# A change to a kernel

A Trainium2 kernel in Tile for eight cores. Each change is traced through the code before it is run; then its result is given, and at the end why.

## The inputs

From the reference program:

~~~python
kernel_name = 'mk_seq_preln_d1_jaxref_r4_826e3a'
_drawn_inputs = setup_float32
def setup_float32(seed: int=0):
    np.random.seed(seed)
    _w = jnp.asarray
    def _L0_attn_setup():
        import jax, jax.numpy as jnp
        import numpy as np
        import math
        B, N, E, D = (4, 2048, 256, 64)
        key = jax.random.key(0)
        kx, kq, kk, kv, ko = jax.random.split(key, 5)
        x = jax.random.normal(kx, (B, N, E), dtype=jnp.float32)
        wq = jnp.sign(jax.random.normal(kq, (D, E), dtype=jnp.float32)) / math.sqrt(E)
        wk = jnp.sign(jax.random.normal(kk, (D, E), dtype=jnp.float32)) / math.sqrt(E)
        wv = jnp.sign(jax.random.normal(kv, (D, E), dtype=jnp.float32)) / math.sqrt(E)
        wo = jnp.sign(jax.random.normal(ko, (E, D), dtype=jnp.float32)) / math.sqrt(D)
        return {'x': x, 'wq': wq, 'wk': wk, 'wv': wv, 'wo': wo}
    _L0_attn_in = _L0_attn_setup()
    def _L0_ffn_setup():
        import jax, jax.numpy as jnp
        import numpy as np
        import math
        BETA = 0.9
        THRESHOLD = 1.0
        NUM_STEPS = 5
        ALPHA = 2.0
        @jax.custom_vjp
        def spike_fn(u):
            return (u > 0).astype(u.dtype)
        def _spike_fwd(u):
            return (spike_fn(u), u)
        def _spike_bwd(u, g):
            s = jnp.pi / 2.0 * ALPHA * u
            return (g * (ALPHA / 2.0) / (1.0 + s * s),)
        spike_fn.defvjp(_spike_fwd, _spike_bwd)
        key = jax.random.key(0)
        k1, k2, k3 = jax.random.split(key, 3)
        n_embd = 256
        x = jax.random.normal(k1, (4, 512, n_embd), dtype=jnp.float32)
        W_fc = jax.random.normal(k2, (4 * n_embd, n_embd), dtype=jnp.float32) / math.sqrt(n_embd)
        W_proj = jax.random.normal(k3, (n_embd, 4 * n_embd), dtype=jnp.float32) / math.sqrt(4 * n_embd)
        return {'x': x, 'W_fc': W_fc, 'W_proj': W_proj}
    _L0_ffn_in = _L0_ffn_setup()
    _d = {'L0_attn_x': _L0_attn_in['x'], 'L0_attn_wq': _L0_attn_in['wq'], 'L0_attn_wk': _L0_attn_in['wk'], 'L0_attn_wv': _L0_attn_in['wv'], 'L0_attn_wo': _L0_attn_in['wo'], 'L0_ffn_W_fc': _L0_ffn_in['W_fc'], 'L0_ffn_W_proj': _L0_ffn_in['W_proj']}
    _x0 = _d['L0_attn_x']
    _d['L0_attn_x'] = jax.random.normal(jax.random.fold_in(jax.random.key(0), 1), (8, 1024, 256), dtype=_x0.dtype)
    del _x0
    return _d
def setup_float32(seed=0):
    import zlib
    import numpy as np
    out = dict(_drawn_inputs(seed))
    spreads = {}
    factors = {}
    for name, (base, spread) in spreads.items():
        noise = np.random.default_rng([zlib.crc32(name.encode()), seed]).standard_normal(out[name].shape)
        drawn = base * np.exp(spread * noise) if base else spread * noise
        out[name] = jnp.asarray(drawn.astype(out[name].dtype))
    for name, factor in factors.items():
        out[name] = (out[name] * factor).astype(out[name].dtype)
    return out
def setup_inputs():
    return {k: jnp.asarray(v).astype(jnp.bfloat16) for k, v in setup_float32(0).items()}
~~~

## The kernel

This version passes the check below.

~~~python
import math
from contextlib import ExitStack
import concourse.tile as tile
from concourse import mybir
from concourse.bass_types import dram_disjoint_views
from concourse.libnrt import logical_to_physical_core_id
from concourse.masks import make_identity
from concourse.replica_groups import PhysicalAddress, get_dma_mask_from_physical
BF = mybir.dt.bfloat16
F32 = mybir.dt.float32
ALU = mybir.AluOpType
ACT = mybir.ActivationFunctionType
AX = mybir.AxisListType
ENG = mybir.EngineType
N_TOK = 1024
E = 256
D = 64
F = 1024
NT = 8
NCH = 4
EPS = 1e-5
ROUNDS = [(j * E, E) for j in range(NT)]
def spike_thresholds():
    s = sum(0.9**i for i in range(5))
    need = [1.0, 1.0 + 0.9, 1.0 + 0.81 + 1.0, 1.0 + 0.81 + 0.9 + 1.0, 1.0 + 0.729 + 0.81 + 0.9 + 1.0]
    return [v / s for v in need]
def input_shard_spec():
    return {"L0_attn_x": (("core_a", "core_b", "hbm"), None, None)}
def flat(ap):
    return ap.rearrange("p a b -> p (a b)")
def kernel(tc: tile.TileContext, ins: dict, outs: list) -> None:
    nc = tc.nc
    x, out = ins["L0_attn_x"], outs[0]
    xv = x[0].rearrange("(p j) e -> p j e", j=NT)
    views = dram_disjoint_views(out[:, :, :], len(ROUNDS))
    thr = spike_thresholds()
    with (
        tc.sbuf_pool(name="w", bufs=1) as wp,
        tc.sbuf_pool(name="work", bufs=2) as wk,
        tc.psum_pool(name="pu", bufs=2) as pu,
        tc.psum_pool(name="px", bufs=2) as px,
        tc.psum_pool(name="py", bufs=2) as py,
    ):
        recv = [wp.tile([128, 8, n], BF, name=f"recv{r}") for r, (_, n) in enumerate(ROUNDS)]
        x_sb = wp.tile([128, NT, E], BF, name="x")
        wkv_n = wp.tile([128, E], BF, name="wkv_n")
        wq_n = wp.tile([64, E], BF, name="wq_n")
        wo_n = wp.tile([128, 2, D], BF, name="wo_n")
        wfc_n = wp.tile([128, 8, E], BF, name="wfc_n")
        wpj_n = wp.tile([128, 2, F], BF, name="wpj_n")
        ident = wp.tile([128, 128], BF, name="ident")
        warm = wp.tile([128, 512], BF, name="warm")
        wkvT = wp.tile([128, 2, 129], BF, name="wkvT")
        wqT = wp.tile([128, 2, D], BF, name="wqT")
        woT = wp.tile([64, E], BF, name="woT")
        wom = wp.tile([64, 1], BF, name="wom")
        wkv_c = wp.tile([128, E], BF, name="wkv_c")
        wq_c = wp.tile([64, E], BF, name="wq_c")
        junk = wp.tile([128, E], BF, name="junk")
        sm = wp.tile([128, 4], F32, name="sm")
        one = wp.tile([128, 1], F32, name="one")
        xT = wp.tile([128, 2, N_TOK], BF, name="xT")
        ss1 = wp.tile([128, NT], F32, name="ss1")
        junk2 = wp.tile([128, E], BF, name="junk2")
        msq = wp.tile([128, NT], F32, name="msq")
        dev = wp.tile([128, NT], F32, name="dev")
        r2 = wp.tile([128, NT], F32, name="r2")
        r1 = wp.tile([128, NT], F32, name="r1")
        k_sb = wp.tile([128, NT, D], BF, name="k_sb")
        v_sb = wp.tile([128, NT, D], BF, name="v_sb")
        q_sb = wp.tile([128, NT, D + 1], BF, name="q_sb")
        qT = wp.tile([65, N_TOK], BF, name="qT")
        eT = wp.tile([64, D], BF, name="eT")
        u_raw = wp.tile([65, E], BF, name="u_raw")
        u_cen = wp.tile([65, E], BF, name="u_cen")
        u_mean = wp.tile([65, 1], BF, name="u_mean")
        um = wp.tile([64, 1], F32, name="um")
        negm2 = wp.tile([128, NT], F32, name="negm2")
        wfcT = wp.tile([128, 8, 2, 128], BF, name="wfcT")
        wpjT = wp.tile([128, 8, E], BF, name="wpjT")
        x1T = [wp.tile([128, 2, 256], BF, name=f"x1T{c}") for c in range(NCH)]
        x1f = [wp.tile([128, 2, E], BF, name=f"x1f{c}") for c in range(NCH)]
        ss2 = wp.tile([128, NT], F32, name="ss2")
        rr = wp.tile([128, NT], F32, name="rr")
        def bank(pool):
            return pool.tile([128, 1024 if pool is pu else 512], F32, name="bank_" + pool.name)
        with tc.manual_schedule(engines={ENG.PE, ENG.Activation, ENG.DVE, ENG.Pool}), ExitStack() as stack:
            nc.sync.dma_start(out=x_sb[:, 0:4, :], in_=xv[:, 0:4, :])
            nc.sync.dma_start(out=wkv_n[0:64, :], in_=ins["L0_attn_wk"][:, :])
            nc.sync.dma_start(out=wkv_n[64:128, :], in_=ins["L0_attn_wv"][:, :])
            nc.sync.dma_start(out=x_sb[:, 4:8, :], in_=xv[:, 4:8, :])
            nc.sync.dma_start(out=wq_n[:], in_=ins["L0_attn_wq"][:, :])
            nc.sync.dma_start(out=wo_n[:], in_=ins["L0_attn_wo"].rearrange("(c p) d -> p c d", p=128))
            nc.sync.dma_start(out=wfc_n[:], in_=ins["L0_ffn_W_fc"].rearrange("(j p) e -> p j e", p=128))
            nc.sync.dma_start(out=wpj_n[:], in_=ins["L0_ffn_W_proj"].rearrange("(c p) f -> p c f", p=128))
            make_identity(nc, ident[:])
            nc.vector.memset(warm[:], 0.0)
            nc.vector.memset(one[:], 1.0)
            nc.scalar.activation(sm[:, 3:4], one[:], ACT.Sqrt)
            nc.vector.memset(wkvT[:, :, 128:129], -1.0 / E)
            nc.vector.memset(u_raw[64:65, :], 0.0)
            nc.vector.memset(u_cen[64:65, :], 1.0)
            nc.vector.memset(u_mean[64:65, :], 1.0)
            collective = tc.collective(
                replica_groups=[list(range(8))], shared_outs=[t[:] for t in recv], sems=len(ROUNDS) + 1
            )
            cc = stack.enter_context(collective)
            def fill(ap, n):
                for _ in range(n):
                    nc.tensor.matmul(ap, warm[:, 0:128], warm[:], start=True, stop=True)
            xps = {}
            kv = {}
            def x_transpose(c):
                xps[c] = bank(px)
                if c == 0:
                    fill(xps[c][:], 5)
                ps = xps[c][:].bitcast(BF)
                for i in range(2):
                    for k in range(2):
                        o = (k * 2 + i) * 128
                        nc.tensor.transpose(ps[:, o : o + 128], x_sb[:, 2 * c + i, k * 128 : (k + 1) * 128], ident[:])
            def x_evac(c):
                s = slice(c * 256, (c + 1) * 256)
                src = xps[c][:].bitcast(BF)[:, 0:512].rearrange("p (k t) -> p k t", k=2)
                nc.vector.tensor_copy(xT[:, :, s], src)
            def x_square(j):
                if j in (6, 7):
                    nc.vector.tensor_tensor_reduce(
                        junk2[:], x_sb[:, j, :], x_sb[:, j, :], 1.0, 0.0, ALU.mult, ALU.add, ss1[:, j : j + 1]
                    )
                else:
                    nc.scalar.activation(junk[:], x_sb[:, j, :], ACT.Square, accum_out=ss1[:, j : j + 1])
            def project(c):
                h, o = c // 2, (c % 2) * 2
                if o == 0:
                    kv[h] = bank(pu)
                for i in range(2):
                    j = 2 * c + i
                    b = (o + i) * 256
                    for k in range(2):
                        nc.tensor.matmul(
                            kv[h][:, b : b + 129], xT[:, k, j * 128 : (j + 1) * 128], wkvT[:, k, :], start=(k == 0), stop=(k == 1)
                        )
            def half_view(h):
                return kv[h][:].rearrange("p (i n) -> p i n", i=4), slice(4 * h, 4 * h + 4)
            def half_stats(h):
                v, s = half_view(h)
                nc.scalar.activation(msq[:, s], v[:, :, 128], ACT.Square, scale=16.0)
                nc.vector.scalar_tensor_tensor(
                    dev[:, s], ss1[:, s], E * EPS, msq[:, s], op0=ALU.add, op1=ALU.subtract
                )
                nc.vector.reciprocal(r2[:, s], dev[:, s])
            def half_k(h):
                v, s = half_view(h)
                nc.scalar.copy(k_sb[:, s, :], v[:, :, 0:D])
                nc.scalar.copy(q_sb[:, s, D], v[:, :, 128])
            def half_v(h):
                v, s = half_view(h)
                nc.vector.tensor_tensor(
                    v_sb[:, s, :], v[:, :, D : 2 * D], r2[:, s].unsqueeze(2).to_broadcast([128, 4, D]), op=ALU.mult
                )
            def half_r(h):
                s = slice(4 * h, 4 * h + 4)
                nc.scalar.activation(r1[:, s], r2[:, s], ACT.Sqrt)
            wps = bank(py)
            wpb = wps[:].bitcast(BF)
            x_transpose(0)
            x_transpose(1)
            for j in range(4):
                x_square(j)
            nc.scalar.activation(junk[0:64, :], wq_n[:], ACT.Copy, accum_out=sm[0:64, 1:2])
            x_square(4)
            x_square(5)
            nc.gpsimd.tensor_scalar(wq_c[:], wq_n[:], float(E), sm[0:64, 1:2], op0=ALU.mult, op1=ALU.subtract)
            nc.vector.tensor_scalar(junk2[:], wkv_n[:], 1.0, 0.0, op0=ALU.mult, op1=ALU.add, accum_out=sm[:, 0:1])
            x_evac(0)
            nc.vector.tensor_scalar(wkv_c[:], wkv_n[:], float(E), sm[:, 0:1], op0=ALU.mult, op1=ALU.subtract)
            x_evac(1)
            for k in range(2):
                nc.tensor.transpose(wpb[:, k * 128 : (k + 1) * 128], wkv_c[:, k * 128 : (k + 1) * 128], ident[:])
            x_square(6)
            nc.vector.tensor_copy(wkvT[:, :, 0:128], wpb[:, 0:256].rearrange("p (k n) -> p k n", k=2))
            x_transpose(2)
            project(0)
            x_transpose(3)
            x_evac(2)
            x_square(7)
            x_evac(3)
            project(1)
            half_stats(0)
            half_k(0)
            project(2)
            project(3)
            half_v(0)
            for k in range(2):
                nc.tensor.transpose(wpb[0:64, 512 + k * 128 : 512 + (k + 1) * 128], wo_n[:, k, :], ident[:])
            for k in range(2):
                nc.tensor.transpose(wpb[:, 256 + k * 64 : 256 + (k + 1) * 64], wq_c[:, k * 128 : (k + 1) * 128], ident[0:64, 0:64])
            half_stats(1)
            half_k(1)
            half_v(1)
            nc.vector.tensor_copy(flat(wqT[:]), wpb[:, 256:384])
            half_r(0)
            nc.scalar.activation(woT[:], wpb[0:64, 512:768], ACT.Copy, accum_out=sm[0:64, 2:3])
            nc.gpsimd.tensor_scalar(wom[:], sm[0:64, 2:3], -1.0 / E, None, op0=ALU.mult)
            half_r(1)
            wfps = bank(pu)[:].bitcast(BF)
            def wfc_transpose(f):
                for k in range(2):
                    o = (f * 2 + k) * 128
                    nc.tensor.transpose(wfps[:, o : o + 128], wfc_n[:, f, k * 128 : (k + 1) * 128], ident[:])
            def wfc_evac(f, n, copy):
                copy(wfcT[:, f : f + n].rearrange("p a b c -> p (a b c)"), wfps[:, f * 256 : (f + n) * 256])
            for f in range(4):
                wfc_transpose(f)
            qps = bank(px)
            eu = bank(px)
            for j in range(4):
                nc.tensor.matmul(eu[0:64, 0:64], v_sb[:, j, :], k_sb[:, j, :], start=(j == 0), stop=False)
            for j in range(4, NT):
                nc.tensor.matmul(eu[0:64, 0:64], v_sb[:, j, :], k_sb[:, j, :], start=False, stop=(j == NT - 1))
            for j in range(NT):
                for k in range(2):
                    nc.tensor.matmul(
                        qps[:, j * D : (j + 1) * D], xT[:, k, j * 128 : (j + 1) * 128], wqT[:, k, :], start=(k == 0), stop=(k == 1)
                    )
            def q_scale(h):
                s = slice(4 * h, 4 * h + 4)
                nc.vector.tensor_tensor(
                    q_sb[:, s, 0:D],
                    qps[:, h * 256 : (h + 1) * 256].rearrange("p (i d) -> p i d", i=4),
                    r1[:, s].unsqueeze(2).to_broadcast([128, 4, D]),
                    op=ALU.mult,
                )
            qtp = bank(py)[:].bitcast(BF)
            def q_transpose(j):
                nc.tensor.transpose(qtp[0:65, j * 128 : (j + 1) * 128], q_sb[:, j, :], ident[:])
            def q_evac(j, n):
                nc.scalar.copy(qT[:, j * 128 : (j + n) * 128], qtp[0:65, j * 128 : (j + n) * 128])
            def wpj_transpose(g):
                ps = bank(py)[:].bitcast(BF)
                for i in range(4):
                    for k in range(2):
                        f = 4 * g + i
                        o = (i * 2 + k) * 128
                        nc.tensor.transpose(ps[:, o : o + 128], wpj_n[:, k, f * 128 : (f + 1) * 128], ident[:])
                return ps
            nc.scalar.activation(eT[:], eu[0:64, 0:64], ACT.Copy, scale=math.sqrt(3.0 / D) * 2.0**-12)
            q_scale(0)
            nc.tensor.matmul(eu[0:64, 64 : 64 + E], eT[:], woT[:], start=True, stop=True)
            nc.tensor.matmul(eu[0:64, 320:321], eT[:], wom[:], start=True, stop=True)
            wfc_evac(0, 2, nc.scalar.copy)
            for j in range(4):
                q_transpose(j)
            nc.vector.tensor_scalar(u_cen[0:64, 0:128], eu[0:64, 64:192], eu[0:64, 320:321], None, op0=ALU.add)
            q_scale(1)
            nc.scalar.copy(um[0:64, :], eu[0:64, 320:321])
            q_evac(0, 2)
            nc.scalar.activation(u_cen[0:64, 128:256], eu[0:64, 192:320], ACT.Identity, bias=um[0:64, :])
            for f in range(4, 8):
                wfc_transpose(f)
            wfc_evac(2, 2, nc.scalar.copy)
            xa = {}
            us = {}
            hs = {}
            ys = {}
            yb = {}
            mk = {}
            def attn_t(c):
                xa[c] = [bank(px), None]
                for k in range(2):
                    nc.tensor.matmul(
                        xa[c][0][:, k * 256 : (k + 1) * 256],
                        u_cen[:, k * 128 : (k + 1) * 128],
                        qT[:, c * 256 : (c + 1) * 256],
                        start=True,
                        stop=True,
                    )
            def attn_n(c):
                xa[c][1] = bank(px)
                for i in range(2):
                    j = 2 * c + i
                    nc.tensor.matmul(
                        xa[c][1][:, i * 256 : (i + 1) * 256],
                        qT[:, j * 128 : (j + 1) * 128],
                        u_raw[:],
                        start=True,
                        stop=True,
                    )
            def attn(c):
                attn_t(c)
                attn_n(c)
            def x1_transposed(c):
                a = xa[c][0]
                step = 1 if c == 0 else 2
                for k in range(0, 2, step):
                    nc.vector.tensor_tensor(
                        x1T[c][:, k : k + step, :],
                        a[:, k * 256 : (k + step) * 256].rearrange("p (k t) -> p k t", k=step),
                        xT[:, k : k + step, c * 256 : (c + 1) * 256],
                        op=ALU.add,
                    )
            ats = {}
            def attn_evac(c):
                ats[c] = wk.tile([128, 512], F32, name="at")
                nc.scalar.copy(ats[c][:], xa[c][1][:])
            def resid(c):
                nc.gpsimd.tensor_tensor(flat(x1f[c][:]), ats[c][:], flat(x_sb[:, 2 * c : 2 * c + 2, :]), op=ALU.add)
            def stats2(j):
                c, i = j // 2, j % 2
                nc.scalar.activation(
                    junk[:], x1f[c][:, i, :], ACT.Square, bias=negm2[:, j : j + 1], accum_out=ss2[:, j : j + 1]
                )
            def rr2(c):
                s = slice(2 * c, 2 * c + 2)
                nc.vector.tensor_scalar(rr[:, s], ss2[:, s], 1.0 / E, EPS, op0=ALU.mult, op1=ALU.add)
                nc.vector.reciprocal(rr[:, s], rr[:, s])
            def ffn1(c, g, pieces=1):
                if g == 0:
                    hs[c] = wk.tile([128, 8, 256], BF, name="hs")
                u = bank(pu)
                def mm(k, i):
                    nc.tensor.matmul(
                        u[:, i * 256 : (i + 1) * 256],
                        wfcT[:, 4 * g + i, k, :],
                        x1T[c][:, k, :],
                        start=(k == 0 and i % 2 == 0),
                        stop=(k == 1 and i % 2 == 1),
                    )
                if c == 0 and g == 0:
                    for k in range(2):
                        for i in range(4):
                            mm(k, i)
                else:
                    for h in range(2):
                        for k in range(2):
                            for i in range(2):
                                mm(k, 2 * h + i)
                ru = wk.tile([128, 1024], BF, name="ru")
                w = 1024 // pieces
                for p in range(pieces):
                    nc.scalar.activation(ru[:, p * w : (p + 1) * w], u[:, p * w : (p + 1) * w], ACT.Relu)
                return ru
            def square(c, g, ru, pieces=1):
                h = flat(hs[c][:, 4 * g : 4 * g + 4, :])
                w = 1024 // pieces
                for p in range(pieces):
                    s = slice(p * w, (p + 1) * w)
                    nc.vector.tensor_tensor(h[:, s], ru[:, s], ru[:, s], op=ALU.mult)
            def ffn2_part(c, i, f0, f1):
                if f0 == 0:
                    ys[c, i] = bank(py)
                for f in range(f0, f1):
                    nc.tensor.matmul(
                        ys[c, i][:, 0:E], hs[c][:, f, i * 128 : (i + 1) * 128], wpjT[:, f, :], start=(f == 0), stop=(f == 7)
                    )
            def y_evac(c, i):
                if i == 0:
                    yb[c] = wk.tile([128, 2, E], BF, name="yb")
                j = 2 * c + i
                nc.scalar.activation(yb[c][:, i, :], ys[c, i][:, 0:E], ACT.Copy, scale=rr[:, j : j + 1])
            def ffn2(c, i):
                ffn2_part(c, i, 0, 8)
                y_evac(c, i)
            def masks(j):
                m = [wk.tile([128, E], BF, name=f"m{k}") for k in range(5)]
                for k in range(5):
                    nc.vector.tensor_scalar(m[k][:], yb[j // 2][:, j % 2, :], thr[k], 0.2, op0=ALU.is_gt, op1=ALU.mult)
                return m
            def count(j):
                m = masks(j)
                nc.gpsimd.tensor_tensor(m[0][:], m[0][:], x1f[j // 2][:, j % 2, :], op=ALU.add)
                nc.gpsimd.tensor_tensor(m[0][:], m[0][:], m[1][:], op=ALU.add)
                nc.vector.tensor_tensor(m[2][:], m[2][:], m[3][:], op=ALU.add)
                return m
            def count2(m):
                nc.vector.tensor_tensor(m[2][:], m[2][:], m[4][:], op=ALU.add)
            def count3(j, m):
                nc.vector.tensor_tensor(recv[j][:, 0, :], m[0][:], m[2][:], op=ALU.add)
            def sum_pe(j, m):
                acc = bank(px)
                for k in range(6):
                    src = x1f[j // 2][:, j % 2, :] if k == 0 else m[k - 1][:]
                    nc.tensor.matmul(acc[:, 0:E], ident[:], src, start=(k == 0), stop=(k == 5))
                nc.scalar.copy(recv[j][:, 0, :], acc[:, 0:E])
            def send(r):
                c0, n = ROUNDS[r]
                of = views[r].rearrange("r (p j) e -> p r (j e)", j=NT)
                for arm in tc.SwitchCoreId([ENG.Pool, ENG.SP]):
                    rank = arm.logical % 8
                    base = arm.logical - rank
                    me = arm.pa.phys
                    node = arm.node_id_4
                    dst = logical_to_physical_core_id(base, node)
                    if rank:
                        pa = PhysicalAddress.from_phys(dst, node_id=node)
                        mask = get_dma_mask_from_physical(me, dst)
                        cc.remote_dma(
                            recv[r][:, rank, :],
                            recv[r][:, 0, :],
                            remote_sem=cc.sems[r],
                            pid=pa.pnc,
                            routing_id=pa.rid,
                            dma_engine_mask=mask,
                            local_sem=cc.sems[len(ROUNDS)],
                        )
                        if r == len(ROUNDS) - 1:
                            cc.wait_inc(
                                cc.sems[len(ROUNDS)],
                                len(ROUNDS) * mask.bit_count(),
                                acquire_for_writing=[t[:, 0, :] for t in recv],
                                block_collective=True,
                            )
                    else:
                        if r == 0:
                            cc.wait_entry_barrier(synchronizes=[t[:] for t in recv])
                        num = sum(
                            get_dma_mask_from_physical(logical_to_physical_core_id(base + s, node), me).bit_count()
                            for s in range(1, 8)
                        )
                        nc.sync.dma_start(out=of[:, 0, c0 : c0 + n], in_=recv[r][:, 0, :])
                        cc.wait_inc(cc.sems[r], num, acquire=[recv[r][:, 1:8, :]])
                        nc.sync.dma_start(out=of[:, 1:8, c0 : c0 + n], in_=recv[r][:, 1:8, :])
            def mean2():
                mp = bank(py)
                for j in range(NT):
                    nc.tensor.matmul(mp[:, j : j + 1], qT[:, j * 128 : (j + 1) * 128], u_mean[:], start=True, stop=True)
                nc.vector.tensor_copy(negm2[:], mp[:, 0:NT])
            attn_t(0)
            for j in range(4, NT):
                q_transpose(j)
            x1_transposed(0)
            wps0 = wpj_transpose(0)
            wfc_evac(4, 4, nc.vector.tensor_copy)
            nc.scalar.copy(u_raw[0:64, :], eu[0:64, 64 : 64 + E])
            nc.scalar.copy(u_mean[0:64, :], eu[0:64, 320:321])
            q_evac(2, 2)
            ru = ffn1(0, 0)
            q_evac(4, 4)
            attn_n(0)
            attn(1)
            nc.vector.tensor_copy(flat(wpjT[:, 0:4]), wps0[:])
            attn_evac(0)
            resid(0)
            x1_transposed(1)
            square(0, 0, ru)
            ru = ffn1(0, 1)
            mean2()
            attn_evac(1)
            resid(1)
            wps = wpj_transpose(1)
            nc.vector.tensor_copy(flat(wpjT[:, 4:8]), wps[:])
            square(0, 1, ru)
            stats2(0)
            stats2(1)
            rr2(0)
            for c in (1, 2):
                for g in range(2):
                    j = 2 * c - 3 + g
                    if j >= 0:
                        m = count(j)
                    ru = ffn1(c, g)
                    if g == 0:
                        attn(c + 1)
                        x1_transposed(c + 1)
                    stats2(2 * c + g)
                    if g == 1:
                        rr2(c)
                    else:
                        attn_evac(c + 1)
                    if j >= 0:
                        count2(m)
                    square(c, g, ru)
                    if g == 0:
                        resid(c + 1)
                    if j >= 0:
                        count3(j, m)
                        send(j)
                    ffn2(c - 1, g)
            m = count(3)
            ru = ffn1(3, 0)
            stats2(6)
            stats2(7)
            count2(m)
            square(3, 0, ru)
            rr2(3)
            ffn2(2, 0)
            count3(3, m)
            send(3)
            ffn2(2, 1)
            m = count(4)
            ru = ffn1(3, 1, pieces=2)
            count2(m)
            square(3, 1, ru, pieces=2)
            count3(4, m)
            send(4)
            m = count(5)
            count2(m)
            ffn2_part(3, 0, 0, 4)
            ffn2_part(3, 1, 0, 4)
            ffn2_part(3, 0, 4, 8)
            y_evac(3, 0)
            ffn2_part(3, 1, 4, 8)
            y_evac(3, 1)
            count3(5, m)
            send(5)
            m6 = masks(6)
            m7 = masks(7)
            sum_pe(6, m6)
            send(6)
            sum_pe(7, m7)
            send(7)
~~~

## The check

Each version is built for the chip and then run in the instruction-level simulator with its race detector on. The run must end, and the outputs must be finite and agree with the reference within bounds. A version can fail by a data race, a semaphore race, a deadlock, NaN or inf, wrong values, a read of memory that it has not written, or a refusal by the build. The simulator fills memory that was never written with NaN and refuses most reads of bytes that still belong to an earlier tile. Tile gives a tile its slot at its first write; tiles of one tag take their slots in the order in which the code first writes them, while other ready work may be reordered; a deadlock over slots is found when the kernel is built.

## Change 1, to the kernel above

~~~diff
--- before.py
+++ after.py
@@ -189,20 +189,25 @@
             project(1)
             half_stats(0)
             half_k(0)
+            for k in range(2):
+                nc.tensor.transpose(wpb[0:64, 512 + k * 128 : 512 + (k + 1) * 128], wo_n[:, k, :], ident[:])
             project(2)
             project(3)
             half_v(0)
             for k in range(2):
-                nc.tensor.transpose(wpb[0:64, 512 + k * 128 : 512 + (k + 1) * 128], wo_n[:, k, :], ident[:])
-            for k in range(2):
                 nc.tensor.transpose(wpb[:, 256 + k * 64 : 256 + (k + 1) * 64], wq_c[:, k * 128 : (k + 1) * 128], ident[0:64, 0:64])
-            half_stats(1)
+            v1, s1 = half_view(1)
+            nc.scalar.activation(msq[:, s1], v1[:, :, 128], ACT.Square, scale=16.0)
+            nc.vector.scalar_tensor_tensor(
+                dev[:, s1], ss1[:, s1], E * EPS, msq[:, s1], op0=ALU.add, op1=ALU.subtract
+            )
             half_k(1)
-            half_v(1)
-            nc.vector.tensor_copy(flat(wqT[:]), wpb[:, 256:384])
             half_r(0)
             nc.scalar.activation(woT[:], wpb[0:64, 512:768], ACT.Copy, accum_out=sm[0:64, 2:3])
             nc.gpsimd.tensor_scalar(wom[:], sm[0:64, 2:3], -1.0 / E, None, op0=ALU.mult)
+            nc.vector.tensor_copy(flat(wqT[:]), wpb[:, 256:384])
+            nc.vector.reciprocal(r2[:, s1], dev[:, s1])
+            half_v(1)
             half_r(1)
             wfps = bank(pu)[:].bitcast(BF)
             def wfc_transpose(f):
@@ -215,15 +220,13 @@
                 wfc_transpose(f)
             qps = bank(px)
             eu = bank(px)
-            for j in range(4):
-                nc.tensor.matmul(eu[0:64, 0:64], v_sb[:, j, :], k_sb[:, j, :], start=(j == 0), stop=False)
-            for j in range(4, NT):
-                nc.tensor.matmul(eu[0:64, 0:64], v_sb[:, j, :], k_sb[:, j, :], start=False, stop=(j == NT - 1))
-            for j in range(NT):
+            def q_project(j):
                 for k in range(2):
                     nc.tensor.matmul(
                         qps[:, j * D : (j + 1) * D], xT[:, k, j * 128 : (j + 1) * 128], wqT[:, k, :], start=(k == 0), stop=(k == 1)
                     )
+            def energy(j):
+                nc.tensor.matmul(eu[0:64, 0:64], v_sb[:, j, :], k_sb[:, j, :], start=(j == 0), stop=(j == NT - 1))
             def q_scale(h):
                 s = slice(4 * h, 4 * h + 4)
                 nc.vector.tensor_tensor(
@@ -245,21 +248,32 @@
                         o = (i * 2 + k) * 128
                         nc.tensor.transpose(ps[:, o : o + 128], wpj_n[:, k, f * 128 : (f + 1) * 128], ident[:])
                 return ps
+            for j in range(4):
+                energy(j)
+            for j in range(NT):
+                q_project(j)
+            for j in range(4, NT):
+                energy(j)
+            wfc_evac(0, 2, nc.scalar.copy)
+            q_scale(0)
             nc.scalar.activation(eT[:], eu[0:64, 0:64], ACT.Copy, scale=math.sqrt(3.0 / D) * 2.0**-12)
-            q_scale(0)
+            for j in range(4):
+                q_transpose(j)
+            q_scale(1)
+            wfc_evac(2, 2, nc.vector.tensor_copy)
             nc.tensor.matmul(eu[0:64, 64 : 64 + E], eT[:], woT[:], start=True, stop=True)
             nc.tensor.matmul(eu[0:64, 320:321], eT[:], wom[:], start=True, stop=True)
-            wfc_evac(0, 2, nc.scalar.copy)
-            for j in range(4):
+            q_evac(0, 2)
+            nc.vector.tensor_scalar(u_cen[0:64, :], eu[0:64, 64 : 64 + E], eu[0:64, 320:321], None, op0=ALU.add)
+            for j in range(4, NT):
                 q_transpose(j)
-            nc.vector.tensor_scalar(u_cen[0:64, 0:128], eu[0:64, 64:192], eu[0:64, 320:321], None, op0=ALU.add)
-            q_scale(1)
-            nc.scalar.copy(um[0:64, :], eu[0:64, 320:321])
-            q_evac(0, 2)
-            nc.scalar.activation(u_cen[0:64, 128:256], eu[0:64, 192:320], ACT.Identity, bias=um[0:64, :])
             for f in range(4, 8):
                 wfc_transpose(f)
-            wfc_evac(2, 2, nc.scalar.copy)
+            q_evac(2, 2)
+            q_evac(4, 4)
+            wfc_evac(4, 2, nc.scalar.copy)
+            nc.scalar.copy(u_raw[0:64, :], eu[0:64, 64 : 64 + E])
+            nc.scalar.copy(u_mean[0:64, :], eu[0:64, 320:321])
             xa = {}
             us = {}
             hs = {}
@@ -267,21 +281,20 @@
             yb = {}
             mk = {}
             def attn_t(c):
-                xa[c] = [bank(px), None]
+                a = bank(px)
+                xa[c] = [a[:, 0:256], (bank(py) if c == 0 else a)[:, 256:512], None]
                 for k in range(2):
                     nc.tensor.matmul(
-                        xa[c][0][:, k * 256 : (k + 1) * 256],
-                        u_cen[:, k * 128 : (k + 1) * 128],
-                        qT[:, c * 256 : (c + 1) * 256],
-                        start=True,
-                        stop=True,
-                    )
+                        xa[c][k], u_cen[:, k * 128 : (k + 1) * 128], qT[:, c * 256 : (c + 1) * 256], start=True, stop=True
+                    )
+                if c:
+                    xa[c][0] = a
             def attn_n(c):
-                xa[c][1] = bank(px)
+                xa[c][2] = bank(px)
                 for i in range(2):
                     j = 2 * c + i
                     nc.tensor.matmul(
-                        xa[c][1][:, i * 256 : (i + 1) * 256],
+                        xa[c][2][:, i * 256 : (i + 1) * 256],
                         qT[:, j * 128 : (j + 1) * 128],
                         u_raw[:],
                         start=True,
@@ -291,19 +304,18 @@
                 attn_t(c)
                 attn_n(c)
             def x1_transposed(c):
-                a = xa[c][0]
-                step = 1 if c == 0 else 2
-                for k in range(0, 2, step):
+                s = slice(c * 256, (c + 1) * 256)
+                if c == 0:
+                    for k in range(2):
+                        nc.vector.tensor_tensor(x1T[0][:, k, :], xa[0][k], xT[:, k, s], op=ALU.add)
+                else:
                     nc.vector.tensor_tensor(
-                        x1T[c][:, k : k + step, :],
-                        a[:, k * 256 : (k + step) * 256].rearrange("p (k t) -> p k t", k=step),
-                        xT[:, k : k + step, c * 256 : (c + 1) * 256],
-                        op=ALU.add,
+                        x1T[c][:], xa[c][0][:].rearrange("p (k t) -> p k t", k=2), xT[:, :, s], op=ALU.add
                     )
             ats = {}
             def attn_evac(c):
                 ats[c] = wk.tile([128, 512], F32, name="at")
-                nc.scalar.copy(ats[c][:], xa[c][1][:])
+                nc.scalar.copy(ats[c][:], xa[c][2][:])
             def resid(c):
                 nc.gpsimd.tensor_tensor(flat(x1f[c][:]), ats[c][:], flat(x_sb[:, 2 * c : 2 * c + 2, :]), op=ALU.add)
             def stats2(j):
@@ -359,26 +371,22 @@
                     yb[c] = wk.tile([128, 2, E], BF, name="yb")
                 j = 2 * c + i
                 nc.scalar.activation(yb[c][:, i, :], ys[c, i][:, 0:E], ACT.Copy, scale=rr[:, j : j + 1])
-            def ffn2(c, i):
-                ffn2_part(c, i, 0, 8)
-                y_evac(c, i)
             def masks(j):
-                m = [wk.tile([128, E], BF, name=f"m{k}") for k in range(5)]
+                m = mk[j] = [wk.tile([128, E], BF, name=f"m{k}") for k in range(5)]
                 for k in range(5):
                     nc.vector.tensor_scalar(m[k][:], yb[j // 2][:, j % 2, :], thr[k], 0.2, op0=ALU.is_gt, op1=ALU.mult)
-                return m
-            def count(j):
-                m = masks(j)
+            def pool_add(j):
+                m = mk[j]
                 nc.gpsimd.tensor_tensor(m[0][:], m[0][:], x1f[j // 2][:, j % 2, :], op=ALU.add)
                 nc.gpsimd.tensor_tensor(m[0][:], m[0][:], m[1][:], op=ALU.add)
-                nc.vector.tensor_tensor(m[2][:], m[2][:], m[3][:], op=ALU.add)
-                return m
-            def count2(m):
-                nc.vector.tensor_tensor(m[2][:], m[2][:], m[4][:], op=ALU.add)
-            def count3(j, m):
-                nc.vector.tensor_tensor(recv[j][:, 0, :], m[0][:], m[2][:], op=ALU.add)
-            def sum_pe(j, m):
+            def dve_add(j, k):
+                nc.vector.tensor_tensor(mk[j][2][:], mk[j][2][:], mk[j][k][:], op=ALU.add)
+            def finish(j):
+                nc.vector.tensor_tensor(recv[j][:, 0, :], mk[j][0][:], mk[j][2][:], op=ALU.add)
+                send(j)
+            def sum_pe(j):
                 acc = bank(px)
+                m = mk[j]
                 for k in range(6):
                     src = x1f[j // 2][:, j % 2, :] if k == 0 else m[k - 1][:]
                     nc.tensor.matmul(acc[:, 0:E], ident[:], src, start=(k == 0), stop=(k == 5))
@@ -427,86 +435,78 @@
                     nc.tensor.matmul(mp[:, j : j + 1], qT[:, j * 128 : (j + 1) * 128], u_mean[:], start=True, stop=True)
                 nc.vector.tensor_copy(negm2[:], mp[:, 0:NT])
             attn_t(0)
-            for j in range(4, NT):
-                q_transpose(j)
             x1_transposed(0)
             wps0 = wpj_transpose(0)
-            wfc_evac(4, 4, nc.vector.tensor_copy)
-            nc.scalar.copy(u_raw[0:64, :], eu[0:64, 64 : 64 + E])
-            nc.scalar.copy(u_mean[0:64, :], eu[0:64, 320:321])
-            q_evac(2, 2)
+            wfc_evac(6, 2, nc.vector.tensor_copy)
             ru = ffn1(0, 0)
-            q_evac(4, 4)
             attn_n(0)
             attn(1)
+            x1_transposed(1)
             nc.vector.tensor_copy(flat(wpjT[:, 0:4]), wps0[:])
             attn_evac(0)
             resid(0)
-            x1_transposed(1)
             square(0, 0, ru)
             ru = ffn1(0, 1)
             mean2()
+            wps1 = wpj_transpose(1)
             attn_evac(1)
             resid(1)
-            wps = wpj_transpose(1)
-            nc.vector.tensor_copy(flat(wpjT[:, 4:8]), wps[:])
-            square(0, 1, ru)
-            stats2(0)
-            stats2(1)
-            rr2(0)
-            for c in (1, 2):
-                for g in range(2):
-                    j = 2 * c - 3 + g
-                    if j >= 0:
-                        m = count(j)
-                    ru = ffn1(c, g)
-                    if g == 0:
-                        attn(c + 1)
-                        x1_transposed(c + 1)
-                    stats2(2 * c + g)
-                    if g == 1:
-                        rr2(c)
-                    else:
-                        attn_evac(c + 1)
-                    if j >= 0:
-                        count2(m)
-                    square(c, g, ru)
-                    if g == 0:
-                        resid(c + 1)
-                    if j >= 0:
-                        count3(j, m)
-                        send(j)
-                    ffn2(c - 1, g)
-            m = count(3)
-            ru = ffn1(3, 0)
-            stats2(6)
-            stats2(7)
-            count2(m)
+            nc.vector.tensor_copy(flat(wpjT[:, 4:8]), wps1[:])
+            def slot(c, g, j, stats, pieces=1):
+                nonlocal ru
+                if j >= 0:
+                    y_evac(j // 2, j % 2)
+                pc, pg = (c, 0) if g else (c - 1, 1)
+                square(pc, pg, ru)
+                if j > 0:
+                    finish(j - 1)
+                if j >= 0:
+                    masks(j)
+                    pool_add(j)
+                    dve_add(j, 3)
+                for t in stats:
+                    stats2(t)
+                ru = ffn1(c, g, pieces)
+                if g == 0 and c < 3:
+                    attn(c + 1)
+                    x1_transposed(c + 1)
+                    attn_evac(c + 1)
+                    resid(c + 1)
+                if j >= 0:
+                    dve_add(j, 4)
+                if stats and stats[-1] % 2:
+                    rr2(stats[-1] // 2)
+                if c:
+                    ffn2_part(c - 1, g, 0, 8)
+            slot(1, 0, -1, (0, 1))
+            slot(1, 1, 0, (2, 3))
+            slot(2, 0, 1, (4,))
+            slot(2, 1, 2, (5, 6))
+            slot(3, 0, 3, (7,))
+            y_evac(2, 0)
             square(3, 0, ru)
-            rr2(3)
-            ffn2(2, 0)
-            count3(3, m)
-            send(3)
-            ffn2(2, 1)
-            m = count(4)
-            ru = ffn1(3, 1, pieces=2)
-            count2(m)
-            square(3, 1, ru, pieces=2)
-            count3(4, m)
-            send(4)
-            m = count(5)
-            count2(m)
-            ffn2_part(3, 0, 0, 4)
-            ffn2_part(3, 1, 0, 4)
-            ffn2_part(3, 0, 4, 8)
+            finish(3)
+            masks(4)
+            pool_add(4)
+            ru = ffn1(3, 1, 2)
+            square(3, 1, ru, 2)
+            dve_add(4, 3)
+            dve_add(4, 4)
+            ffn2_part(2, 1, 0, 8)
+            y_evac(2, 1)
+            finish(4)
+            masks(5)
+            pool_add(5)
+            dve_add(5, 3)
+            dve_add(5, 4)
+            ffn2_part(3, 0, 0, 8)
             y_evac(3, 0)
-            ffn2_part(3, 1, 4, 8)
+            masks(6)
+            finish(5)
+            ffn2_part(3, 1, 0, 8)
             y_evac(3, 1)
-            count3(5, m)
-            send(5)
-            m6 = masks(6)
-            m7 = masks(7)
-            sum_pe(6, m6)
+            masks(7)
+            sum_pe(6)
             send(6)
-            sum_pe(7, m7)
+            sum_pe(7)
             send(7)
~~~

### Trace

1. The diff, hunk by hunk.
- The `wo_n` transposes move ahead of `project(2)`; they write `wpb[0:64, 512:768]`.
- `half_stats(1)` is opened up. `reciprocal(r2[:, s1])` and `half_v(1)` move behind the `wqT` copy, `woT` and `wom`.
- `q_project` and `energy` become functions. Energy 0-3, q 0-7, energy 4-7 fill `eu` and `qps` (px).
- `q_transpose`, `q_evac`, `wfc_evac`, `u_raw` and `u_mean` are reordered. `u_cen` becomes one DVE instruction and `um` is unused.
- `attn_t(0)` puts k = 1 in a py bank. `attn_n` uses `xa[c][2]`.
- `count*` become `masks`, `pool_add`, `dve_add` and `finish`, with `mk[j]` holding the masks.
- The loop becomes `slot(c, g, j, stats)` with an unrolled tail. `rr2` is now called on a condition over `stats`.

2. Is `wpb` read before all its parts are written? `woT` reads 512:768 after the early transposes, and `wqT` reads 256:384 after the `wq_c` transposes. The parts are disjoint columns of one tile. A 2-byte transpose overwrites and nothing accumulates there. `half_r(0)` reads only `r2[:, 0:4]`, which `half_stats(0)` wrote. `reciprocal(r2[:, s1])` comes after `dev[:, s1]`, and both `half_v(1)` and `half_r(1)` come after the reciprocal. Closed.

3. Does the q work break the energy group? `energy(0)` has start at `eu[0:64, 0:64]` and `energy(7)` has stop. The q matmuls between them write `qps`, another px bank. The zero region of a start is one bank, as the Trainium skill's PSUM page states, so the bits of `eu` survive. The later starts at `eu[0:64, 64:320]` and column 320 clear bits only, and the 0:64 data are already complete. `u_cen[0:64, :]` takes one PSUM tensor and a pointer scalar, and the scalar does not count as a second tensor.

4. px slots (two), in order of first write: x0, x1, x2, x3, eu, qps, a0, n0, a1, n1. `qps` ends at `q_scale(1)` and `eu` at the `u_mean` copy, both coded before `attn_t(0)`. a1 needs a0 released, which `x1_transposed(0)` does. n1 needs n0 or a1 released, and for n0 that is `attn_evac(0)`, coded later on ACT. Can that close a cycle? ACT has only the ReLU of `ffn1(0, 0)` ahead, fed by earlier PE work, and `attn_evac(0)` needs n0, also earlier on PE. The DVE's `x1_transposed(1)` needs only a1. No cycle. In slot(1,0), a2 follows `x1_transposed(1)` and n2 follows `attn_evac(1)`. In slot(2,0), a3 and n3 follow the corresponding reads of chunk 2.

5. py slots (two): wps, qtp, t0, wps0, mp, wps1, then `ys`. t0 takes the slot of wps, whose last reads are the `woT` and `wqT` copies. wps0 needs `q_evac(4, 4)`, now coded earlier. mp takes t0's slot after `x1_transposed(0)`. wps1 needs the copy into `wpjT[:, 0:4]`, which comes earlier. `ys[0,0]` needs mp copied out, `ys[0,1]` needs wps1 copied out, and `ys[1,0]` in slot(2,0) follows `y_evac(0, 0)` of slot(1,1). In the tail, `ys[3,0]` follows `y_evac(2, 0)` and `ys[3,1]` follows `y_evac(2, 1)`.

6. pu slots (two): kv0, kv1, wfps, then `u`. wfps follows `half_v(0)`. `ffn1(0, 0)` follows `half_v(1)`. `ffn1(0, 1)` follows `wfc_evac(6, 2)`. Each later `u` needs the ReLU of two calls earlier.

7. Work tags, two slots each. `yb[2]` is first written after slot(3,0) and needs `masks(1)`, done in slot(2,0). `yb[3]` needs `masks(3)`, done in slot(3,0). `masks(6)` needs the m tiles of 4, released by `finish(4)`. `masks(7)` needs `finish(5)`, coded before it. `hs[2]` is first written by `square(2, 0)` in slot(2,1), after `ffn2_part(0, 1)` in slot(1,1). `hs[3]` follows `ffn2_part(1, 1)`. `nonlocal ru` binds the `ru` of `kernel`, assigned earlier.

8. The `attn_t` names: for c = 0, `xa[0]` is two APs and None, and `x1_transposed(0)` reads each. For c > 0, `xa[c][0] = a` replaces the AP after the matmuls, and the whole 512-column bank is read as p, 2, 256. Shapes agree with `x1T[c]`.

9. Statistics for `y_evac`. The reader is `scale=rr[:, j : j + 1]` and the only writer is `rr2(c)`, over columns 2c and 2c+1. Its one remaining call is `if stats and stats[-1] % 2: rr2(stats[-1] // 2)`. By hand:
- slot(1,0), stats (0,1): last 1, odd, `rr2(0)` writes 0:2.
- slot(1,1), (2,3): last 3, `rr2(1)` writes 2:4.
- slot(2,0), (4,): last 4, even, no call.
- slot(2,1), (5,6): last 6, even, no call.
- slot(3,0), (7,): last 7, `rr2(3)` writes 6:8.

10. Does the tail supply `rr2(2)`? The old loop called `rr2(c)` at g = 1 for c = 1 and 2, so columns 4:6 were covered. The new tail runs `y_evac`, `square`, `finish`, `masks`, `pool_add`, `ffn1`, `dve_add`, `ffn2_part`, `sum_pe` and `send`. None of them calls `rr2`. `rr` comes from `wp.tile([128, NT], F32, name="rr")` with no memset. `ss2[:, 4:6]` is written by `stats2(4)` and `stats2(5)`, but nothing turns it into `rr[:, 4:6]`.

11. The first read is `y_evac(2, 0)` after slot(3,0): j = 4, `scale=rr[:, 4:5]`, bytes 16 to 19 of each partition in `rr`. `y_evac(2, 1)` then reads column 5. `rr` sits in a bufs=1 pool under its own tag, so no other tile supplied those bytes, and the simulator holds NaN there. The product would fill `yb[2]` with NaN. If the comparison `is_gt` gives 0 on NaN, the output could stay finite with masks of zero, so the fault is named best by the read itself.

12. Remaining places. `finish(j)` writes `recv[j][:, 0, :]` before `send(j)`, and the sends run 0 to 7 in order, so the `r == 0` and last-round waits keep their positions. `stats2(6)` in slot(2,1) reads `x1f[3]`, written by `resid(3)` in slot(2,0).

13. Weighing: slots, PSUM groups and sends show no cycle or race. The missing `rr2(2)` is certain on every schedule, and `y_evac(2, 0)` meets it first as a read of never-written SBUF. NaN on the way is the second description of the same event, and wrong values the third. The forecast is a failure by an unwritten read.

Verdict before the run: it reads memory that it has not written, or goes out of bounds (chance of passing: 3 in 100).

### Result

The version read memory that it had not written, or went out of bounds.

~~~text
concourse.bass_interp.WorkerFailure: Worker process crashed during simulation: 1 (exit code 1), 4 (exit code 1), 5 (exit code 1)
Worker 1 raised RuntimeError: Attempt to read data for sbuf tensor rr_162 (id: 58) accessed memory that's uninitialized
(The other workers' errors are in this exception's `raised`, and on stderr.)
~~~

## Trying a fix

Steps 9 to 11 found this fault: the message's `rr_162` is the tile `rr`, whose columns 4:6 `y_evac(2, 0)` and `y_evac(2, 1)` read. `stats[-1] % 2` tests only the last entry, so 5 in `(5, 6)` is missed. Testing every entry supplies `rr2(2)`.

~~~diff
--- before.py
+++ after.py
@@ -475,6 +475,7 @@
                 if j >= 0:
                     dve_add(j, 4)
-                if stats and stats[-1] % 2:
-                    rr2(stats[-1] // 2)
+                for t in stats:
+                    if t % 2:
+                        rr2(t // 2)
                 if c:
                     ffn2_part(c - 1, g, 0, 8)
~~~

The odd entries 1, 3, 5 and 7 now call `rr2` once each for chunks 0 to 3, after both statistics of the chunk and before its first `y_evac`. In `slot(2, 1)` the DVE waits only for `stats2(5)`, which ACT runs before the ReLU of `ffn1(2, 1)`, so no cycle arises. No tile or slot is added. The remaining risk is a fault in the tail or sends that the early stop hid; the slot orders recounted there hold. Chance of passing: 91 in 100.

The patched version passed the check.

The pass confirms that the missing call was the whole of the failure under this check; the patched version was not run on a chip. It cures the fault, since the `rr` columns of chunk 2 are now computed, and gives up no part of the change. A plain `rr2(2)` in the tail before `y_evac(2, 0)` would also supply them; no run tested that place.

## Why change 1 failed

The deciding rule, that a version can fail by a read of memory that it has not written, comes from the check. Before the change, the loop called `rr2(c)` at g = 1 for c = 1 and 2, whatever the statistics order. A chip would be harmed (not run): chunk 2's scale would be whatever those bytes held, so its values would meet the `thr` thresholds wrongly scaled.

The trace in hindsight. Steps 9 to 11 decided it, and they hold: the hand run of `stats[-1] % 2` over the five slots, the search of the tail for `rr2(2)`, and the missing memset. The message confirms the tile, but not the column or that `y_evac(2, 0)` read first. The result settles the doubt in step 11 between a NaN and an unwritten read: the read itself was reported. The slot walks of steps 4 to 7 agree with the pass, since the patched version keeps the lines that they walk.

To carry over. When a loop's fixed calls become a condition over a list passed per call, run the condition for every list and for every column the consumers read; a test of only the last entry skips a trigger that stands earlier in a list.
